# A change to a kernel

A Trainium2 kernel in raw Bass. Each change is traced through the code before it is run; then its result is given, and at the end why.

## The inputs

From the reference program:

~~~python
kernel_name = 'mk_conv_attn_hybrid_d2_conv_nchw512_r2_a7524b'
~~~

The reference program's inputs, by name, type and shape:

~~~text
x: float32 [2, 256, 32, 32]
L0_conv_norm_w: float32 [256]
L0_conv_norm_b: float32 [256]
L0_conv_wq: float32 [256, 256]
L0_conv_bq: float32 [256]
L0_conv_wk: float32 [256, 256]
L0_conv_bk: float32 [256]
L0_conv_wv: float32 [256, 256]
L0_conv_bv: float32 [256]
L0_conv_wp: float32 [256, 256]
L0_conv_bp: float32 [256]
L1_attn_Wq: float32 [256, 256]
L1_attn_bq: float32 [256]
L1_attn_Wk: float32 [256, 256]
L1_attn_bk: float32 [256]
L1_attn_Wv: float32 [256, 256]
L1_attn_bv: float32 [256]
L1_attn_Wo: float32 [256, 256]
L1_attn_bo: float32 [256]
L1_ffn_Wg: float32 [256, 8]
L1_ffn_bg: float32 [8]
L1_ffn_W1: float32 [8, 256, 384]
L1_ffn_b1: float32 [8, 384]
L1_ffn_W2: float32 [8, 384, 256]
L1_ffn_b2: float32 [8, 256]
~~~

## The kernel

This version passes the check below. Parts that the changes do not touch are left out, as marked.

~~~python
from contextlib import ExitStack
import numpy as np
import concourse.bass as bass
from concourse import mybir
ALU = mybir.AluOpType
ACT = mybir.ActivationFunctionType
AX_X = mybir.AxisListType.X
F32 = mybir.dt.float32
F16 = mybir.dt.float16
U32 = mybir.dt.uint32
P = 128
B = 2
C = 256
CC = C // P
N = 1024
NT = N // P
# ... lines 17 to 25 left out
T = B * N
# ... lines 27 to 81 left out
def conv_attn_moe_kernel(nc, g, out):
    with ExitStack() as ctx:
        def sb(name, shape, dt=F32):
            return ctx.enter_context(nc.sbuf_tensor(name, shape, dt))
        def sem(name):
            return ctx.enter_context(nc.semaphore(name))
# ... lines 88 to 95 left out
        ps = ctx.enter_context(nc.psum_tensor("ps", [P, 8, 512], F32))
        psS = ps[:, 0:2, :].rearrange("p a n -> p (a n)")
        psV = ps[:, 2:6, :].rearrange("p a n -> p (a n)").rearrange("p (j c) -> p j c", c=C)
# ... lines 99 to 118 left out
        WQ, WK, WV, WP = range(4)
        prep = sb("prep", [P, 3 * 1024 + 256], F16)
        wpT = view(prep, 0, [CC, C], F32)
        A = [view(prep, 2 + i, [CC, C], F16) for i in range(2)]
        UW = [view(prep, 4 + 1.25 * i, [CC, C + 1], F16) for i in range(2)]
        gq = sb("gq", [P, CC])
        bo16 = [sb(f"bo16_{i}", [1, C], F16)[:, :] for i in "hl"]
# ... lines 126 to 134 stand in the diff
        l0 = sb("l0", [P, 24 * 1024], F16)
        x_sb = [view(l0, 24 * b, [CC, N], F32) for b in range(B)]
        h = [[view(l0, 24 * b + 8 + 4 * i, [CC, N], F16) for i in range(2)] for b in range(B)]
        z = [[view(l0, 24 * b + 16 + 4 * i, [CC, N], F16) for i in range(2)] for b in range(B)]
        bn = sb("bn", [P, B * CC, 2, 6])
        mv = sb("mv", [P, B * CC, 2])
        gn = sb("gn", [P, 8, B * CC])
# ... lines 142 to 146 left out
        uT = sb("uT", [P, 2, C + 1])
        u = [sb(f"u_{i}", [P, 2, C], F16) for i in "hl"]
        sm = sb("sm", [P, 5, B * NT])
        t1 = sb("t1", [P, B, NT, C])
        tst = sb("tst", [P, NT, 6])
# ... lines 152 to 164 left out
        val = [sb(f"val{b}", [P, NT, C]) for b in range(B)]
# ... lines 166 to 188 left out
        def step_fills(n):
            if n + 1 < B * NT:
# ... lines 191 to 197 left out
        for n in range(B * NT):
# ... lines 199 to 212 left out
            return sum(t == RING[f][0] for t, _, _ in RING[:f + 1])
        def high_count(f):
            return sum(hi for _, hi, _ in RING[:f + 1])
        filled, v_taken, a_taken, high_made = sem("filled"), sem("v_taken"), sem("a_taken"), sem("high_made")
        sums_full, sums_taken = sem("sums_full"), sem("sums_taken")
        def fills(name):
            return [f for f, (_, _, n) in enumerate(RING) if n == name]
# ... lines 220 to 225 stand in the diff
        inv32_in, inv_in = sem("inv32_in"), sem("inv_in")
        rows_ready, mean_ready, spread_ready, affine_ready = sem("rows_ready"), sem("mean_ready"), sem("spread_ready"), sem("affine_ready")
        h32_ready, h0_high, h0_low, h1_high, h1_low = sem("h32_ready"), sem("h0_high"), sem("h0_low"), sem("h1_high"), sem("h1_low")
        bias_ready, p_high, p_low, u_ready = sem("bias_ready"), sem("p_high"), sem("p_low"), sem("u_ready")
        var_ready, rstd_ready, xf32_ready, xf_high, xf_ready = (sem(n) for n in ("var_ready", "rstd_ready", "xf32_ready", "xf_high", "xf_ready"))
        spec_ready, peak_ready, exp_ready, weight_ready = (sem(n) for n in ("spec_ready", "peak_ready", "exp_ready", "weight_ready"))
        y_ready, y_high, y_low = sem("y_ready"), sem("y_high"), sem("y_low")
        cx_half, cx_high, cx_low0, cx_low1 = sem("cx_half"), sem("cx_high"), sem("cx_low0"), sem("cx_low1")
        shift_ready = sem("shift_ready")
        yn_ready, bo_high, bo_ready = sem("yn_ready"), sem("bo_high"), sem("bo_ready")
        crossed, wh_ready, vi_weighed = sem("crossed"), sem("wh_ready"), sem("vi_weighed")
        v_step = sem("v_step")
        root_ready = sem("root_ready")
        out_sem = sem("out_sem")
        consts_made = sem("consts_made")
        ACTV = nc.scalar.activation
        V, PL, PE = nc.vector, nc.gpsimd, nc.tensor
        xrows = nc.dram_tensor("token_rows_dram", (T, C), F32).ap()
        yrows = nc.dram_tensor("expert_rows_dram", (2 * T + TILES * P, C), F32).ap()
        late_consts = uT[:, :, :].rearrange("p a c -> p (a c)")
        small_a, small_b = (u[i][:, :, :].rearrange("p a c -> p (a c)").bitcast(F32) for i in range(2))
        const16 = late_consts[:, 0:2 * P + TT].bitcast(F16)
        ident16, before, all_ones, iota128 = (const16[:, k * P:(k + 1) * P] for k in range(4))
# ... lines 249 to 258 left out
        rows = [val[b][:, :, :] for b in range(B)]
# ... lines 260 to 287 left out
        outT = view(l0, 32, [B * CC, N], F32)
        tt = t1[:, :, :, :].rearrange("p b j c -> p (b j) c")
        ffn_in, b1_in, b2_in = sem("ffn_in"), sem("b1_in"), sem("b2_in")
        stage_in = [sem("stage_in0"), sem("stage_in1")]
        we_high, we_low = sem("we_high"), sem("we_low")
        row_out = sem("row_out")
        gate_ready, gexp_ready, choice_ready, perm_part, idx_ready, where_ready = (
            sem(n) for n in ("gate_ready", "gexp_ready", "choice_ready", "perm_part", "idx_ready", "where_ready"))
        gates_ready, weighed, pool_added, pool_combined = sem("gates_ready"), sem("weighed"), sem("pool_added"), sem("pool_combined")
        POOL_PAIRS, TURN_ORDER = (1, 5), (0, 2, 1, 3, 4, 6, 5, 7)
        OUT_PAIRS = ((0, 1), (2, 3), (6,), (4, 5), (7,))
        hot_ready, hot_weighed, hot_chosen = sem("hot_ready"), sem("hot_weighed"), sem("hot_chosen")
        gathered = [sem(f"gathered{k}") for k in range(6)]
        scattered = [sem(f"scattered{k}") for k in range(4)]
        first_copied, second_copied = sem("first_copied"), sem("second_copied")
        x_turned, xt_high, xt_low, hid_full, gelu_done, hid_high, hid_low, y_full, y_taken = (
            sem(n) for n in ("x_turned", "xt_high", "xt_low", "hid_full", "gelu_done", "hid_high", "hid_low", "y_full", "y_taken"))
        y_in = [[sem(f"y{c + 1}_in{q}") for q in range(8)] for c in range(2)]
        combined, out_turned, out_taken, last_taken = sem("combined"), sem("out_turned"), sem("out_taken"), sem("last_taken")
# ... lines 307 to 309 left out
            return ps[:, n, :].rearrange("p (k t) -> p k t", k=CC)
        block = ctx.enter_context(nc.Block())
        @block.sync
        def _(sp):
            for b in range(B):
                for k in range(CC):
# ... lines 316 to 322 stand in the diff
            for i, name in enumerate(["inv_hi", "inv_lo"]):
                sp.dma_start(inv[i][:, :], g[name]).then_inc(inv_in, 16)
            sp.wait_ge(sums_full, B * NT)
            sp.dma_start(inv32, g["inv_f32"]).then_inc(inv32_in, 16)
            sp.dma_start(wg_sb[:, :, :], g["L1_ffn_Wg"].rearrange("(k p) e -> p k e", p=P)).then_inc(ffn_in, 16)
            for e in range(E):
                sp.dma_start(b1_sb[:, E - 1 - e, :], g["L1_ffn_b1"][e].rearrange("(k p) -> p k", p=P), allow_slow_non_contiguous=True).then_inc(b1_in, 16)
            def stage_load(n):
                if n == 0:
                    sp.wait_ge(filled, FIRST[f"U{B * NT - 1}"] + 1)
# ... lines 333 to 338 left out
            sp.wait_ge(sums_full, B * NT)
            sp.wait_ge(u_ready, B * NT)
# ... lines 341 to 344 left out
            sp.wait_ge(spec_ready, B)
            for e in range(E):
                sp.dma_start(b2_all[:, E - 1 - e, :], g["L1_ffn_b2"][e].partition_broadcast(P)).then_inc(b2_in, 16)
            for b in range(B):
# ... lines 349 to 361 left out
                sp.wait_ge(out_taken, 1 + max(TURN_ORDER.index(q) for q in pairs))
                if TURN_ORDER[-1] in pairs:
                    sp.wait_ge(last_taken, 1)
                sp.dma_start(out[b].rearrange("(k p) a b -> p k (a b)", p=P)[:, :, of], outT[:, b * CC:(b + 1) * CC, of]).then_inc(out_sem, 16)
            sp.wait_ge(out_sem, 16 * len(OUT_PAIRS))
        @block.gpsimd
# ... lines 368 to 374 stand in the diff
                pool.dma_start(qkv_row[:, n * C:(n + 1) * C], g[f"L1_attn_{name}"].rearrange("(a n) -> a n", a=1)).then_inc(late_in, 16)
            pool.wait_ge(consts_made, 2)
            def group_root(b):
                wait_taken(pool, fills(f"gn{b}")[1])
                PL.tensor_tensor(gn[:, 3, b * CC:(b + 1) * CC], gn[:, 5, b * CC:(b + 1) * CC], half_neg[:, 0:CC], ALU.pow).then_inc(root_ready, 1)
            group_root(0)
# ... lines 381 to 385 left out
            for n in range(B * NT):
                if n == 2:
                    group_root(1)
                if n in (4, 5):
                    k = n - 4
                    pool.wait_ge(h1_high, k + 1)
                    PL.tensor_tensor(h[1][1][:, k, :], h32[:, k, :], h[1][0][:, k, :], ALU.subtract).then_inc(h1_low, 1)
                pool.wait_ge(p_high, n + 1)
# ... lines 394 to 400 stand in the diff
                o = (n % 2) * 2 * CC * H
                PL.tensor_tensor(experts[:, E - 1 - n // 2, o + CC * H:o + 2 * CC * H], stage[n % 2],
                                 experts[:, E - 1 - n // 2, o:o + CC * H], ALU.subtract).then_inc(we_low, 1)
            def cross_products(b):
                for half in range(2):
                    wait_taken(pool, fills(f"Q{b}")[NT * (half + 1) - 1])
                    a = slice(2 * half, 2 * half + 2)
                    for n, (qi, ki) in enumerate([(1, 0), (0, 1)]):
                        PL.tensor_tensor(cross_pool[b][n][:, a, :], qk[:, qi::2, 0:C][:, a, :], qk[:, ki::2, C:2 * C][:, a, :], ALU.mult).then_inc(crossed, 1)
            def weigh_imaginary(b):
                pool.wait_ge(wh_ready, b + 1)
                vi = val[b][:, 1::2, :].rearrange("p a (h d) -> p a h d", d=DK)
                for n, row in enumerate((4, 3)):
                    w = wh[:, row, :].rearrange("p (a h) -> p a h", h=HEADS).unsqueeze(3).to_broadcast([P, 4, HEADS, DK])
# ... lines 415 to 439 left out
            pool.wait_ge(row_out, 16 * B)
# ... lines 441 to 452 left out
            for n, q in enumerate(POOL_PAIRS):
                pool.wait_ge(weighed, n + 1)
                js = slice(2 * q, 2 * q + 2)
                PL.tensor_tensor(ygot[:, 0, js, :], ygot[:, 0, js, :], ygot[:, 1, js, :], ALU.add).then_inc(pool_added, 1)
                pool.wait_ge(pool_added, n + 1)
                PL.tensor_tensor(tt[:, js, :], tt[:, js, :], ygot[:, 0, js, :], ALU.add).then_inc(pool_combined, 1)
        @block.scalar
        def _(act):
            for n, name in enumerate(["wq", "wk", "wv", "wp"]):
                act.dma_start(wraw[:, n, :].rearrange("p (k c) -> p k c", k=CC),
                              g[f"L0_conv_{name}"].rearrange("(k p) c -> p k c", p=P)).then_inc(w_in, 16)
            for n, name in enumerate(["Wq", "Wk", "Wv", "Wo"]):
                act.dma_start(wraw[:, 4 + n, :].rearrange("p (k c) -> p k c", k=CC),
                              g[f"L1_attn_{name}"].rearrange("(k p) c -> p k c", p=P)).then_inc(aw_in, 16)
            def make_high(f, dst, src, **kw):
                act.wait_ge(filled, f + 1)
                ACTV(dst, src, ACT.Identity, **kw).then_inc(high_made, 1)
            def take(f, dst, src, **kw):
                act.wait_ge(filled, f + 1)
                ACTV(dst, src, ACT.Identity, **kw).then_inc(a_taken, 1)
            def attn_weight_high(w):
                f = FIRST[f"attnW{w}"]
                dst = woW[0][:, :, :] if w == 3 else qkvW[0][:, :, w * C:(w + 1) * C]
                make_high(f, dst, bank(f).rearrange("p (k c) -> p k c", k=CC))
            def normalise(b):
# ... lines 478 to 480 left out
                for k in range(CC):
                    q = b * CC + k
                    ACTV(h32[:, k, :], x_sb[b][:, k, :], ACT.Identity, bias=gn[:, 7, q:q + 1],
                         scale=gn[:, 6, q:q + 1]).then_inc(h32_ready, 1)
            def z_high(b, m, half):
                wait_taken(act, FIRST["small"])
                f = FIRST[f"G{b}_{m}_{half}"]
                make_high(f, z[b][0][:, m, half * 512:(half + 1) * 512], bank(f), bias=gq[:, m:m + 1])
            def x_high(b, m):
# ... lines 490 to 497 stand in the diff
            def xf_hi_part(b, i):
                act.wait_ge(xf32_ready, 2 * b + i + 1)
                part = slice(4 * i, 4 * i + 4)
                ACTV(xf[0][:, part, :], xf32[b][:, part, :], ACT.Identity).then_inc(xf_high, 1)
            def take_qkv(b, chunks=range(NT)):
                for k in range(2 * chunks[0], 2 * chunks[-1] + 2):
# ... lines 504 to 508 left out
            def delays(b):
                act.wait_ge(peak_ready, b + 1)
                ACTV(dspace[b][2][0:HEADS, :], dspace[b][0][0:HEADS, :], ACT.Exp, bias=top[:, 16:17], scale=1.0 / (N * DK)).then_inc(exp_ready, 1)
            def y_hi(b):
                for i in range(2):
                    act.wait_ge(y_ready, 2 * b + i + 1)
                    ACTV(Y[0][:, i::2, :], Y32[:, i::2, :], ACT.Identity).then_inc(y_high, 1)
            def cx_hi(b):
                wait_taken(act, FIRST[f"I{b}"] + 1)
                ACTV(cx[0][:, 0, :], cx32[:, 0, :], ACT.Identity).then_inc(cx_high, 1)
                for i, half in enumerate((slice(0, HALF), slice(HALF, N))):
# ... lines 520 to 523 left out
                    ACTV(cx[0][:, 1, half], cx32[:, 1, half], ACT.Identity).then_inc(cx_high, 1)
            def expert_high(n):
                act.wait_ge(stage_in[n % 2], 16 * (n // 2 + 1))
                if n == 0:
                    act.wait_ge(sums_full, B * NT)
# ... lines 529 to 535 left out
                ACTV(experts[:, E - 1 - n // 2, o:o + CC * H], stage[n % 2], ACT.Identity).then_inc(we_high, 1)
            def normal_rows(b):
                act.wait_ge(shift_ready, b + 1)
                for j in range(NT):
                    last = ACTV(rows[b][:, j, :], t1[:, b, j, :], ACT.Identity, bias=trs[:, 2, j:j + 1], scale=trs[:, 1, j:j + 1])
                last.then_inc(yn_ready, 1)
            def turned_tokens(b, parts=range(4)):
                for k in parts:
                    f = fills(f"YT{b}")[k]
                    take(f, tT[b][:, :, k * 2 * P:(k + 1) * 2 * P], bank(f).rearrange("p (k t) -> p k t", k=CC))
            normalise(0)
            f = FIRST["A"]
            make_high(f, A[0].rearrange("p k c -> p (k c)"), bank(f), scale=ATT_SCALE)
            f = FIRST["UW"]
# ... lines 550 to 575 stand in the diff
                if n == 7:
# ... lines 577 to 592 stand in the diff
            take_qkv(0, range(6, NT))
            out_bias_high()
            x_high(1, 0)
            x_high(1, 1)
            delays(0)
            take_qkv(1, range(5))
            y_hi(0)
# ... lines 600 to 619 left out
            ACTV(gt[:, 1, :], gt[:, 0, :], ACT.Exp).then_inc(gexp_ready, 1)
            act.wait_ge(hot_ready, 1)
            for c in range(2):
                last = ACTV(onehot_t[:, c * TT:(c + 1) * TT, TILES:], hot[:, c * TT:(c + 1) * TT, :], ACT.Identity, scale=float(c + 1))
# ... lines 624 to 626 left out
            def take_gathered(s):
# ... lines 628 to 630 left out
                ACTV(xT[0][:, s % 3, :], psx[s % 2], ACT.Identity).then_inc(xt_high, 1)
            def hidden_values(s):
# ... lines 633 to 636 left out
                for m in range(HC):
                    last = ACTV(hf[:, s % 3, m * P:(m + 1) * P], psh[s % 2][:, m * P:(m + 1) * P], ACT.Gelu,
                                bias=b1_sb[:, bass.ds(e, 1), m])
# ... lines 640 to 643 left out
                ACTV(hh[0][:, s % 3, :], hf[:, s % 3, :], ACT.Identity).then_inc(hid_high, 1)
# ... lines 645 to 649 left out
            def weigh(q):
                for c in range(2):
                    act.wait_ge(y_in[c][q], 16)
                    for j in (2 * q, 2 * q + 1):
                        last = ACTV(ygot[:, c, j, :], ygot[:, c, j, :], ACT.Identity, scale=gt[:, 2 + c, j:j + 1])
# ... lines 655 to 657 left out
            for n, q in enumerate(TURN_ORDER):
# ... lines 659 to 662 left out
                ACTV(out_part(q)[:, ks, :], out_bank(n)[:, ks, :], ACT.Identity).then_inc(out_taken, 1)
        @block.vector
        def _(dve):
            steps = [0]
            def step(ins):
                steps[0] += 1
                ins.then_inc(v_step, 1)
                dve.wait_ge(v_step, steps[0])
# ... lines 671 to 679 left out
            def channel_stats(b):
                for q in range(b * CC, (b + 1) * CC):
                    dve.wait_ge(x_in[q], 16)
                    for s in range(2):
                        last = V.bn_stats(bn[:, q, s, :], x_sb[b][:, q % CC, s * 512:(s + 1) * 512])
# ... lines 685 to 687 left out
            def group_mean(b):
                q = slice(b * CC, (b + 1) * CC)
                f = fills(f"gn{b}")[0]
                full(f)
                V.tensor_copy(gn[:, 1, q], bank(f)[:, 0:CC]).then_inc(v_taken, 1)
                wait_taken(dve, f)
                step(V.tensor_tensor(gn[:, 2, q], mv[:, q, 0], gn[:, 1, q], ALU.subtract))
                step(V.tensor_tensor(gn[:, 4, q], gn[:, 2, q], gn[:, 2, q], ALU.mult))
                V.tensor_tensor(gn[:, 4, q], gn[:, 4, q], mv[:, q, 1], ALU.add).then_inc(spread_ready, 1)
            def group_scale(b):
                f = fills(f"gn{b}")[1]
                full(f)
# ... lines 700 to 706 stand in the diff
                V.tensor_tensor(gn[:, 7, q], cols[:, NB, :], gn[:, 2, q], ALU.subtract).then_inc(affine_ready, 1)
            channel_stats(0)
            group_mean(0)
            f = FIRST["wpT"]
            full(f)
            V.tensor_copy(wpT.rearrange("p k c -> p (k c)"), bank(f)).then_inc(v_taken, 1)
            group_scale(0)
            group_affine(0)
            for k in range(CC):
                dve.wait_ge(h32_ready, k + 1)
# ... lines 717 to 737 left out
            def z_low(b, m, half):
                f = FIRST[f"G{b}_{m}_{half}"]
                s = slice(half * 512, (half + 1) * 512)
                low(f, z[b][1][:, m, s], bank(f), z[b][0][:, m, s], scalar=gq[:, m:m + 1], op0=ALU.add)
            def take_values(n):
                f = FIRST[f"U{n}"]
                full(f)
                V.tensor_tensor(uT[:, n % 2, :], bank(f)[:, 0:C + 1], ub_all, ALU.add).then_inc(v_taken, 1)
            def score_max(n):
                wait_taken(dve, FIRST[f"U{n}"])
                dve.wait_ge(s_full, n + 1)
                r = uT[:, n % 2, C:C + 1]
                step(V.reduce_max(sm[:, 0, n:n + 1], psS, AX_X))
                step(V.tensor_tensor(sm[:, 1, n:n + 1], sm[:, 0, n:n + 1], r, ALU.add))
                V.tensor_tensor(sm[:, 2, n:n + 1], r, sm[:, 1, n:n + 1], ALU.subtract).then_inc(bias_ready, 1)
            def weigh_values(n):
                dve.wait_ge(s_exp, n + 1)
                V.reciprocal(sm[:, 4, n:n + 1], sm[:, 3, n:n + 1]).then_inc(recip_ready, 1)
            def weigh_low(n):
                dve.wait_ge(recip_ready, n + 1)
                dve.wait_ge(u_high, n + 1)
                if n >= 2:
# ... lines 760 to 771 stand in the diff
                return last
            def token_variance():
                for j in range(NT):
                    last = V.bn_aggr(tmv[:, j, :], tst[:, j, :])
                step(last)
                V.tensor_scalar(trs[:, 0, :], tmv[:, :, 1], EPS_TOK, None, ALU.add).then_inc(var_ready, 1)
            def token_stats(b, done=0):
                step(token_moments(b, range(done, NT)))
                token_variance()
            def norm_shift():
                dve.wait_ge(rstd_ready, 1)
                V.scalar_tensor_tensor(out=trs[:, 2, :], in0=tmv[:, :, 0], scalar=-1.0, in1=trs[:, 1, :],
                                       op0=ALU.mult, op1=ALU.mult).then_inc(xshift_ready, 1)
            def token_norm(b):
                dve.wait_ge(rstd_ready, b + 1)
                for j in range(NT):
                    last = V.tensor_scalar(xn[:, j, :], t1[:, b, j, :], tmv[:, j, 0:1], trs[:, 1, j:j + 1],
                                           ALU.subtract, ALU.mult)
                step(last)
            def token_shift(b):
                dve.wait_ge(rstd_ready, B + b + 1)
                V.scalar_tensor_tensor(out=trs[:, 2, :], in0=tmv[:, :, 0], scalar=-1.0, in1=trs[:, 1, :],
                                       op0=ALU.mult, op1=ALU.mult).then_inc(shift_ready, 1)
            def fold_odd(b):
                V.tensor_tensor(xf32[b][:, 0:4, :], xn[:, 0:4, :], xn[:, 4:8, :], ALU.subtract)
            def fold_sum(b):
                V.tensor_tensor(fold[b], xn[:, 0:4, :], xn[:, 4:8, :], ALU.add).then_inc(xf32_ready, 1)
            def fold_even(b):
                x32 = xf32[b]
                dve.wait_ge(xf32_ready, 2 * b + 1)
                V.tensor_tensor(x32[:, 4:6, :], fold[b][:, 0:2, :], fold[b][:, 2:4, :], ALU.subtract)
                V.tensor_tensor(x32[:, 6:8, :], fold[b][:, 0:2, :], fold[b][:, 2:4, :], ALU.add).then_inc(xf32_ready, 1)
            def xf_low(b, i):
                part = slice(4 * i, 4 * i + 4)
                dve.wait_ge(xf_high, 2 * b + i + 1)
                V.tensor_tensor(xf[1][:, part, :], xf32[b][:, part, :], xf[0][:, part, :], ALU.subtract).then_inc(xf_ready, 1)
            def x_low(b, m, k):
                f = fills(f"D{b}_{m}")[k]
                s = slice(k * 512, (k + 1) * 512)
                low(f, xhat[1][:, m, s], bank(f), xhat[0][:, m, s])
            def cross_spectrum(b, halves=range(2)):
                for half in halves:
                    wait_taken(dve, fills(f"Q{b}")[NT * (half + 1) - 1])
                    a, ah = slice(2 * half, 2 * half + 2), slice(2 * half * HEADS, (2 * half + 2) * HEADS)
                    for n, (qi, ki) in enumerate([(0, 0), (1, 1)]):
                        pr = prod[b][n][:, a, :]
                        step(V.tensor_tensor(pr, qk[:, qi::2, 0:C][:, a, :], qk[:, ki::2, C:2 * C][:, a, :], ALU.mult))
                        V.tensor_reduce(cs[:, n, ah], pr.rearrange("p a (h d) -> p (a h) d", d=DK), AX_X, ALU.add)
                    for n in range(2):
                        dve.wait_ge(crossed, 4 * b + 2 * half + n + 1)
                        last = V.tensor_reduce(cs[:, 2 + n, ah], cross_pool[b][n][:, a, :].rearrange("p a (h d) -> p (a h) d", d=DK), AX_X, ALU.add)
# ... lines 823 to 827 left out
                V.tensor_tensor(spec[:, 0, :], rr, cs[:, 4, :], ALU.add)
# ... lines 829 to 831 left out
                V.tensor_tensor(spec[:, 1, :], cs[:, 7, :], cs[:, 5, :], ALU.add).then_inc(spec_ready, 1)
            def delays(b):
# ... lines 834 to 839 left out
                V.tensor_tensor(ep[:, 0, :], ev[:, 0, :], bank(fe)[hs, 0:QUARTER], ALU.add)
# ... lines 841 to 843 left out
                V.tensor_tensor(corr[:, 0:HALF], ep.rearrange("p a b -> p (a b)"), bank(fo)[hs, :], ALU.add)
# ... lines 845 to 855 left out
            def w_fold(b):
# ... lines 857 to 863 left out
                step(V.tensor_tensor(sums, w[:, 0:2 * q], w[:, 2 * q:4 * q], ALU.add))
                V.tensor_tensor(fd[:, 2 * q:3 * q], sums[:, 0:q], sums[:, q:2 * q], ALU.subtract)
                step(V.tensor_tensor(fd[:, 3 * q:4 * q], sums[:, 0:q], sums[:, q:2 * q], ALU.add))
# ... lines 867 to 872 left out
            def apply_delays(b):
# ... lines 874 to 883 left out
                step(V.tensor_tensor(w[3], w[2], w[1], ALU.add))
                def wide(ap):
                    return ap.unsqueeze(3).to_broadcast([P, 4, HEADS, DK])
# ... lines 887 to 897 left out
                V.tensor_tensor(yi, pr[1], heads(prod_pool[b][1]), ALU.add).then_inc(y_ready, 1)
# ... lines 899 to 901 left out
            def inverse(b, ms=range(CC)):
                for m in ms:
# ... lines 904 to 908 left out
                    V.tensor_tensor(ehalf[b][:, m, QUARTER:HALF], e0, bank(fe)[:, 0:QUARTER], ALU.add)
# ... lines 910 to 913 left out
                    first = V.tensor_tensor(cx32[:, m, 0:HALF], ee, bank(fo), ALU.add)
# ... lines 915 to 919 left out
                for i, half in enumerate((slice(0, HALF), slice(HALF, N))):
                    dve.wait_ge(cx_high, 3 * b + 2 + i)
                    V.tensor_tensor(cx[1][:, 1, half], cx32[:, 1, half], cx[0][:, 1, half], ALU.subtract).then_inc(cx_low1, 1)
            def add_attention(b, stats=False):
                for j in range(NT):
                    f = fills(f"O{b}")[j]
                    full(f)
                    V.scalar_tensor_tensor(out=t1[:, b, j, :], in0=bank(f)[:, 0:C], scalar=1.0 / (N * SPEC_SCALE),
                                           in1=t1[:, b, j, :], op0=ALU.mult, op1=ALU.add).then_inc(v_taken, 1)
                    if stats and j:
                        wait_taken(dve, fills(f"O{b}")[j - 1])
                        V.bn_stats(tst[:, j - 1, :], t1[:, b, j - 1, :])
                wait_taken(dve, f)
            def gate_take(b):
                for half, f in enumerate(fills(f"gate{b}")):
# ... lines 935 to 938 left out
            def gate_order(b):
                js = slice(b * NT, (b + 1) * NT)
                step(V.tensor_tensor(sc[:, js, :], sc[:, js, :], trs[:, 1, :].unsqueeze(2).to_broadcast([P, NT, E]), ALU.mult))
                step(V.tensor_tensor(sc[:, js, :], sc[:, js, :], bg_all[:, :].unsqueeze(1).to_broadcast([P, NT, E]), ALU.add))
# ... lines 943 to 952 left out
            def route():
# ... lines 954 to 957 left out
                for c in range(2):
                    last = V.tensor_tensor(by_tile(oh[:, c, :]), iota8.unsqueeze(1).to_broadcast([P, TT, E]),
                                           by_tile(chosen)[:, :, c].unsqueeze(2).to_broadcast([P, TT, E]), ALU.is_equal)
                step(last)
                V.tensor_tensor(oh[:, 2, :], oh[:, 0, :], oh[:, 1, :], ALU.add).then_inc(choice_ready, 1)
# ... lines 963 to 965 left out
                step(V.tensor_tensor_scan(upto, scan_mask, count, 0.0, ALU.mult, ALU.add))
                V.tensor_tensor(off, upto, count, ALU.subtract)
                step(V.tensor_tensor(by_expert(prods), by_expert(upto)[:, :, TT - 1].unsqueeze(2).to_broadcast([P, E, TT]),
                                     thresholds.unsqueeze(1).to_broadcast([P, E, TT]), ALU.is_gt))
                step(V.tensor_reduce(cum[:, 0, :], by_expert(prods), AX_X, ALU.add))
                step(V.tensor_tensor_scan(cum[:, 1, :], scan_mask[:, 1:1 + E], cum[:, 0, :], 0.0, ALU.mult, ALU.add))
                step(V.tensor_tensor(cum[:, 2, :], cum[:, 1, :], cum[:, 0, :], ALU.subtract))
                step(V.scalar_tensor_tensor(out=by_expert(off), in0=cum[:, 2, :].unsqueeze(2).to_broadcast([P, E, TT]), scalar=float(P),
                                            in1=by_expert(off), op0=ALU.mult, op1=ALU.add))
                step(V.tensor_tensor(by_tile(upto), off.rearrange("p (e j) -> p j e", e=E), by_tile(bank(f)[:, 0:TT * E]), ALU.add))
# ... lines 976 to 979 left out
                step(V.tensor_reduce(slot[:, 0, :], oh32.rearrange("p c (j e) -> p (c j) e", e=E), AX_X, ALU.add))
# ... lines 981 to 984 left out
                V.tensor_tensor(hot, iota_tile.unsqueeze(1).to_broadcast([P, 2 * TT, TILES]),
                                     slot[:, 2, :].unsqueeze(2).to_broadcast([P, 2 * TT, TILES]), ALU.is_equal).then_inc(hot_ready, 1)
                dve.wait_ge(hot_ready, 1)
                V.tensor_tensor(onehot_t[:, :, 0:TILES], hot, token_id.unsqueeze(2).to_broadcast([P, 2 * TT, TILES]), ALU.mult).then_inc(hot_weighed, 1)
                for q in range(0, 2 * TT, 8):
                    V.tensor_tensor(onehot_p[:, q:q + 8, :], iota128.unsqueeze(1).to_broadcast([P, 8, P]),
                                    slot[:, 1, q:q + 8].unsqueeze(2).to_broadcast([P, 8, P]), ALU.is_equal).then_inc(perm_part, 1)
# ... lines 992 to 997 left out
                step(V.tensor_tensor(after, iota_tile[0:1, :].unsqueeze(2).to_broadcast([1, TILES, E]),
                                     cum[0:1, 1, :].unsqueeze(1).to_broadcast([1, TILES, E]), ALU.is_ge))
                step(V.tensor_reduce(at_row[0:1, 0, :], after, AX_X, ALU.add))
                step(V.tensor_scalar(at_row[0:1, 1, :], at_row[0:1, 0, :], -1.0, float(E - 1), ALU.mult, ALU.add))
# ... lines 1002 to 1004 left out
                step(V.scalar_tensor_tensor(out=pf[:, 3, :], in0=pf[:, 1, :], scalar=float(T), in1=pf[:, 0, :], op0=ALU.mult, op1=ALU.add))
                step(V.tensor_tensor(pf[:, 4, :], pf[:, 2, :], spare_row, ALU.mult))
                step(V.scalar_tensor_tensor(out=pf[:, 2, :], in0=pf[:, 3, :], scalar=float(T), in1=pf[:, 4, :], op0=ALU.subtract, op1=ALU.add))
                V.tensor_copy(idx[:, 1, :], pf[:, 2, :]).then_inc(idx_ready, 1)
                dve.wait_ge(gexp_ready, 1)
                step(V.tensor_scalar(gt[:, 3, :], gt[:, 1, :], 1.0, None, ALU.add))
# ... lines 1011 to 1034 left out
            def take_result(s):
# ... lines 1036 to 1039 left out
                V.tensor_tensor(ysb[:, s % 4, :], psy[s % 2], b2_all[:, bass.ds(e, 1), :].rearrange("p a c -> p (a c)"), ALU.add).then_inc(y_taken, 1)
            def combine():
                for q in range(8):
                    if q in POOL_PAIRS:
                        continue
                    for c in range(2):
                        dve.wait_ge(y_in[c][q], 16)
                        for j in (2 * q, 2 * q + 1):
                            last = V.scalar_tensor_tensor(out=tt[:, j, :], in0=ygot[:, c, j, :], scalar=gt[:, 2 + c, j:j + 1],
                                                          in1=tt[:, j, :], op0=ALU.mult, op1=ALU.add)
                        if c == 0:
                            step(last)
                    last.then_inc(combined, 1)
                dve.wait_ge(out_turned, 9)
                V.tensor_copy(out_part(TURN_ORDER[-1])[:, 1, :], out_bank(0)[:, 1, :]).then_inc(last_taken, 1)
            f = FIRST["UW"]
            low(f, UW[1][:, :, 0:C], bank(f).rearrange("p (k c) -> p k c", k=CC), UW[0][:, :, 0:C])
            z_low(0, 0, 0)
            z_low(0, 1, 0)
# ... lines 1059 to 1099 stand in the diff
                if n == 7:
# ... lines 1101 to 1117 stand in the diff
            fold_even(1)
            xf_low(1, 0)
            xf_low(1, 1)
            cross_spectrum(0)
            for m in range(CC):
                for k in range(2):
                    x_low(1, m, k)
# ... lines 1125 to 1128 left out
            V.tensor_tensor(wg_sb[:, :, :], wg_sb[:, :, :], bank(f)[:, 0:E].unsqueeze(1).to_broadcast([P, CC, E]), ALU.subtract).then_inc(v_taken, 1)
# ... lines 1130 to 1136 left out
            for j in range(0, 6):
                V.bn_stats(tst[:, j, :], t1[:, 0, j, :])
            apply_delays(1)
            gate_take(0)
            token_stats(0, 6)
# ... lines 1142 to 1146 left out
            token_stats(1, NT - 1)
# ... lines 1148 to 1166 left out
        def _(pe):
            at = [0]
            def fill(name):
                f = at[0]
                at[0] += 1
                assert RING[f][2] == name
                if f < len(RING0):
                    if RING0[f] in RING0[:f]:
                        wait_taken(pe, f - 2)
                elif f < PHASE2 + 2:
                    wait_taken(pe, f - 2)
                elif f < PHASE2 + 4:
# ... lines 1179 to 1184 stand in the diff
            def product(dst, parts, more=()):
                seq = []
                for (lh, ll), (rh, rl) in parts:
                    seq += [(lh, rh), (lh, rl), (ll, rh)]
                seq += list(more)
                for n, (lhs, rhs) in enumerate(seq):
                    last = PE.matmul(dst, lhs, rhs, start=(n == 0), stop=(n == len(seq) - 1))
# ... lines 1192 to 1213 left out
            for m in range(CC):
                for o in range(CC):
                    last = PE.transpose(dst[:, m * C + o * P:m * C + (o + 1) * P], raw(WP, o)[:, m * P:(m + 1) * P], ident)
            last.then_inc(filled, 1)
            group_spreads(0)
            dst = fill("A")
            for m in range(CC):
# ... lines 1221 to 1227 stand in the diff
                for m in range(CC):
                    for o in range(CC):
                        PE.matmul(dst[:, col + m:col + m + 1], raw(w, o)[:, m * P:(m + 1) * P], cols[:, c, o:o + 1], start=(o == 0), stop=(o == CC - 1))
            for o in range(CC):
                PE.matmul(dst[:, 4:5], cols[:, BQ, o:o + 1].to_broadcast([P, P]), cols[:, BK, o:o + 1], start=(o == 0), stop=(o == CC - 1))
            for o in range(CC):
                last = PE.matmul(dst[:, 8:8 + C], cols[:, BV, o:o + 1].to_broadcast([P, P]), wpT[:, o, :], start=(o == 0), stop=(o == CC - 1))
# ... lines 1235 to 1247 left out
            def scores(n):
                b, i = n // NT, n % NT
                if n >= 1:
                    pe.wait_ge(s_exp, n)
                if i in (0, NT // 2):
                    wait_taken(pe, FIRST[f"G{b}_1_{2 * i // NT}"])
                for half in range(2):
                    last = product(psS[:, half * 512:(half + 1) * 512],
# ... lines 1256 to 1263 stand in the diff
                    for k in range(CC):
                        PE.matmul(psV[:, j, k * P:(k + 1) * P], x_sb[b][:, k, j * P:(j + 1) * P], ident, is_transpose=True,
                                  start=(j % 2 == 0 and k == 0), stop=False, skip_group_check=True)
            def sum_values(n):
                b, i = n // NT, n % NT
                pe.wait_ge(p_low, n + 1)
                pe.wait_ge(u_ready, n + 1)
                for j in range(NT):
                    for l, r in ((0, 0), (0, 1), (1, 0)):
                        last = PE.matmul(psV[:, j, :], Pt[l][:, n % 2, j * P:(j + 1) * P], u[r][:, n % 2, :],
                                         start=False, stop=(i == NT - 1), skip_group_check=True)
                last.then_inc(sums_full, 1)
# ... lines 1276 to 1280 left out
            def spectra_even(b, m):
                pe.wait_ge(xf_ready, 2 * b + 2)
                cs_ = slice(m * P, (m + 1) * P)
                dst = fill(f"D{b}_{m}")
                for which in range(2):
                    last = product(dst[:, which * QUARTER:(which + 1) * QUARTER],
# ... lines 1287 to 1293 stand in the diff
                        more = [(dc_row[:, :], qkv_row[:, lo:lo + n])] if j == 6 else []
                        product(fill(f"Q{b}")[:, 0:n], [(hl(xhat, S, k, slice(j * P, (j + 1) * P)), hl(qkvW, S, k, slice(lo, lo + n))) for k in range(CC)],
                                more).then_inc(filled, 1)
            def correlate(b):
                pe.wait_ge(inv32_in, 16)
                pe.wait_ge(spec_ready, b + 1)
# ... lines 1300 to 1347 left out
            def turn_tokens(b, k):
                wait_taken(pe, fills(f"O{b}")[2 * k + 1])
                dst = fill(f"YT{b}")
                for m in range(CC):
                    for a in range(2):
                        last = PE.transpose(dst[:, m * 2 * P + a * P:m * 2 * P + (a + 1) * P], t1[:, b, 2 * k + a, m * P:(m + 1) * P], ident)
# ... lines 1354 to 1371 left out
            def hidden(s):
# ... lines 1373 to 1376 left out
                for m in range(HC):
                    for n, (l, r, k) in enumerate([(l, r, k) for k in range(CC) for l, r in ((0, 0), (0, 1), (1, 0))]):
# ... lines 1379 to 1384 left out
            def results(s):
# ... lines 1386 to 1389 left out
                for n, (l, r, m) in enumerate([(l, r, m) for m in range(HC) for l, r in ((0, 0), (0, 1), (1, 0))]):
# ... lines 1391 to 1404 left out
            for n in range(B * NT):
                scores(n)
                if n + 1 < B * NT:
# ... lines 1408 to 1434 left out
            sum_values(B * NT - 1)
# ... lines 1436 to 1492 left out
            for n, q in enumerate(TURN_ORDER):
# ... lines 1494 to 1505 left out
_INS = ['x', 'L0_conv_norm_w', 'L0_conv_norm_b', 'L0_conv_wq', 'L0_conv_bq', 'L0_conv_wk', 'L0_conv_bk',
        'L0_conv_wv', 'L0_conv_bv', 'L0_conv_wp', 'L0_conv_bp', 'L1_attn_Wq', 'L1_attn_bq', 'L1_attn_Wk',
        'L1_attn_bk', 'L1_attn_Wv', 'L1_attn_bv', 'L1_attn_Wo', 'L1_attn_bo', 'L1_ffn_Wg', 'L1_ffn_bg',
        'L1_ffn_W1', 'L1_ffn_b1', 'L1_ffn_W2', 'L1_ffn_b2']
def kernel(**inputs):
# ... lines 1511 to 1520 left out
    out = nc.dram_tensor("out_0_dram", (B, C, 32, 32), _mybir.dt.float32, kind="ExternalOutput").ap()
# ... lines 1522 to 1524 left out
~~~

## The check

Each version is built for the chip and then run in the instruction-level simulator with its race detector on. The run must end, and the outputs must be finite and agree with the reference within bounds. A version can fail by a data race, a semaphore race, a deadlock, NaN or inf, wrong values, a read of memory that it has not written, or a refusal by the build. The simulator fills memory that was never written with NaN and refuses most reads of bytes that still belong to an earlier tile.

## Change 1, to the kernel above

~~~diff
--- before.py
+++ after.py
@@ -126,9 +126,8 @@
         ub_all = view(late, 16, [C + 1], F32)
         qkvW = [sb(f"qkvW_{i}", [P, CC, 3 * C], F16) for i in "hl"]
         woW = [sb(f"woW_{i}", [P, CC, C], F16) for i in "hl"]
-        cols = sb("cols", [P, 5, CC])
-        NW, NB, BQ, BK, BV = range(5)
-        bp_all = sb("bp_all", [P, C])
+        cols = sb("cols", [P, 6, CC])
+        NW, NB, BQ, BK, BV, BP = range(6)
         bo_row = sb("bo_row", [1, C])
         qkv_row = sb("qkv_row", [1, 3 * C])
         bg_all = sb("bg_all", [P, E])
@@ -220,6 +219,7 @@
         def wait_taken(eng, f):
             eng.wait_ge(v_taken if RING[f][0] == "V" else a_taken, taken_count(f))
         s_full, s_exp = sem("s_full"), sem("s_exp")
+        x_biased, sums_seen = sem("x_biased"), sem("sums_seen")
         recip_ready, u_high, xshift_ready, xn_ready = sem("recip_ready"), sem("u_high"), sem("xshift_ready"), sem("xn_ready")
         x_in = [sem(f"x_in{q}") for q in range(B * CC)]
         w_in, aw_in, small_in, late_in, const_in, fwd_in = sem("w_in"), sem("aw_in"), sem("small_in"), sem("late_in"), sem("const_in"), sem("fwd_in")
@@ -316,7 +316,7 @@
                     sp.dma_start(x_sb[b][:, k, :], g["x"][b].rearrange("(k p) a b -> k p (a b)", p=P)[k]).then_inc(x_in[b * CC + k], 16)
                 if b == 0:
                     sp.dma_start(const[:, :], g["const_f32"]).then_inc(const_in, 16)
-                    for n, name in enumerate(["L0_conv_norm_w", "L0_conv_norm_b", "L0_conv_bq", "L0_conv_bk", "L0_conv_bv"]):
+                    for n, name in enumerate(["L0_conv_norm_w", "L0_conv_norm_b", "L0_conv_bq", "L0_conv_bk", "L0_conv_bv", "L0_conv_bp"]):
                         sp.dma_start(cols[:, n, :], g[name].rearrange("(k p) -> p k", p=P), allow_slow_non_contiguous=True).then_inc(small_in, 16)
             for i, name in enumerate(["fwd_hi", "fwd_lo"]):
                 sp.dma_start(fwd[i][:, :], g[name]).then_inc(fwd_in, 16)
@@ -368,7 +368,6 @@
         def _(pool):
             PL.memset(half_neg[:, :], -0.5).then_inc(consts_made, 1)
             PL.memset(mean_of_all[:, :], 1.0 / C).then_inc(consts_made, 1)
-            pool.dma_start(bp_all[:, :], g["L0_conv_bp"].partition_broadcast(P)).then_inc(late_in, 16)
             pool.dma_start(bo_row[:, :], g["L1_attn_bo"].rearrange("(a n) -> a n", a=1)).then_inc(late_in, 16)
             pool.dma_start(bg_all[:, :], g["L1_ffn_bg"].partition_broadcast(P)).then_inc(late_in, 16)
             for n, name in enumerate(["bq", "bk", "bv"]):
@@ -394,7 +393,7 @@
                 if n >= 2:
                     pool.wait_ge(sums_full, n - 1)
                 PL.tensor_tensor(Pt[1][:, n % 2, :], prob[:, n % 2, :], Pt[0][:, n % 2, :], ALU.subtract).then_inc(p_low, 1)
-                if n == 10:
+                if n == 9:
                     rstd(0)
             def expert_low(n):
                 pool.wait_ge(we_high, n + 1)
@@ -490,8 +489,16 @@
                 for k in range(2):
                     f = fills(f"D{b}_{m}")[k]
                     make_high(f, xhat[0][:, m, k * 512:(k + 1) * 512], bank(f))
+            def with_bias(b, k):
+                act.wait_ge(h32_ready, b * CC + k + 1)
+                ACTV(x_sb[b][:, k, :], x_sb[b][:, k, :], ACT.Identity, bias=cols[:, BP, k:k + 1]).then_inc(x_biased, 1)
+            def take_tokens(b):
+                act.wait_ge(sums_full, NT * (b + 1))
+                for j in range(0, NT, 2):
+                    ACTV(t1[:, b, j:j + 2, :], psV[:, j:j + 2, :], ACT.Identity).then_inc(sums_taken, 1)
             def token_norm():
                 act.wait_ge(xshift_ready, 1)
+                act.wait_ge(sums_taken, NT // 2)
                 for j in range(NT):
                     last = ACTV(xn[:, j, :], t1[:, 0, j, :], ACT.Identity, bias=trs[:, 2, j:j + 1], scale=trs[:, 1, j:j + 1])
                 last.then_inc(xn_ready, 1)
@@ -550,26 +557,30 @@
             make_high(f, UW[0][:, :, 0:C], bank(f).rearrange("p (k c) -> p k c", k=CC))
             z_high(0, 0, 0)
             z_high(0, 1, 0)
+            for k in range(CC):
+                with_bias(0, k)
             for n in range(B * NT):
                 act.wait_ge(bias_ready, n + 1)
                 if n >= 2:
                     act.wait_ge(p_low, n - 1)
                 ACTV(prob[:, n % 2, :], psS, ACT.Exp, bias=sm[:, 2, n:n + 1], accum_out=sm[:, 3, n:n + 1]).then_inc(s_exp, 1)
-                act.wait_ge(s_exp, n + 1)
+                act.wait_ge(recip_ready, n + 1)
                 if n >= 2:
                     act.wait_ge(sums_full, n - 1)
+                ACTV(u[0][:, n % 2, :], uT[:, n % 2, 0:C], ACT.Identity, scale=sm[:, 4, n:n + 1]).then_inc(u_high, 1)
+                act.wait_ge(s_exp, n + 1)
                 ACTV(Pt[0][:, n % 2, :], prob[:, n % 2, :], ACT.Identity).then_inc(p_high, 1)
-                act.wait_ge(recip_ready, n + 1)
-                ACTV(u[0][:, n % 2, :], uT[:, n % 2, 0:C], ACT.Identity, scale=sm[:, 4, n:n + 1]).then_inc(u_high, 1)
                 if n in (1, 2):
                     z_high(0, n - 1, 1)
                 if n == 2:
                     normalise(1)
+                if 3 <= n <= 5:
+                    attn_weight_high(n - 3)
                 if n in (3, 4):
                     act.wait_ge(h32_ready, CC + n - 2)
                     ACTV(h[1][0][:, n - 3, :], h32[:, n - 3, :], ACT.Identity).then_inc(h1_high, 1)
-                if 3 <= n <= 5:
-                    attn_weight_high(n - 3)
+                if n in (4, 5):
+                    with_bias(1, n - 4)
                 if n == 6:
                     z_high(1, 0, 0)
                     z_high(1, 1, 0)
@@ -577,16 +588,19 @@
                     attn_weight_high(3)
                 if n in (8, 9):
                     z_high(1, n - 8, 1)
-                if n == 11:
+                if n == NT:
+                    take_tokens(0)
+                if n == 10:
                     token_norm()
                 if n in (12, 13):
                     xf_hi_part(0, n - 12)
                 if n in (14, 15):
                     x_high(0, n - 14)
             def out_bias_high():
-                act.wait_ge(late_in, 16 * 6)
+                act.wait_ge(late_in, 16 * 5)
                 act.wait_ge(filled, FIRST[f"U{B * NT - 1}"] + 1)
                 ACTV(bo16[0], bo_row[:, :], ACT.Identity, scale=N * SPEC_SCALE).then_inc(bo_high, 1)
+            take_tokens(1)
             take_qkv(0, range(6))
             xf_hi_part(1, 0)
             xf_hi_part(1, 1)
@@ -700,7 +714,7 @@
                 V.tensor_scalar(gn[:, 5, b * CC:(b + 1) * CC], bank(f)[:, 0:CC], EPS_CONV, None, ALU.add).then_inc(v_taken, 1)
             def group_affine(b):
                 q = slice(b * CC, (b + 1) * CC)
-                dve.wait_ge(small_in, 16 * 5)
+                dve.wait_ge(small_in, 16 * 6)
                 dve.wait_ge(root_ready, b + 1)
                 step(V.tensor_tensor(gn[:, 6, q], gn[:, 3, q], cols[:, NW, :], ALU.mult))
                 step(V.tensor_tensor(gn[:, 2, q], gn[:, 1, q], gn[:, 6, q], ALU.mult))
@@ -760,12 +774,12 @@
                     dve.wait_ge(sums_full, n - 1)
                 V.scalar_tensor_tensor(out=u[1][:, n % 2, :], in0=uT[:, n % 2, 0:C], scalar=sm[:, 4, n:n + 1],
                                        in1=u[0][:, n % 2, :], op0=ALU.mult, op1=ALU.subtract).then_inc(u_ready, 1)
-            def take_tokens(b):
+            def sums_moments(b):
                 dve.wait_ge(sums_full, NT * (b + 1))
-                for j in range(0, NT, 2):
-                    V.tensor_tensor(t1[:, b, j:j + 2, :], psV[:, j:j + 2, :],
-                                    bp_all[:, :].unsqueeze(1).to_broadcast([P, 2, C]), ALU.add).then_inc(sums_taken, 1)
-                dve.wait_ge(sums_taken, (NT // 2) * (b + 1))
+                for j in range(NT):
+                    last = V.bn_stats(tst[:, j, :], psV[:, j, :])
+                last.then_inc(sums_seen, 1)
+                dve.wait_ge(sums_seen, b + 1)
             def token_moments(b, js):
                 for j in js:
                     last = V.bn_stats(tst[:, j, :], t1[:, b, j, :])
@@ -1059,41 +1073,39 @@
             take_values(0)
             for n in range(B * NT):
                 if n == NT + 1:
-                    dve.wait_ge(late_in, 16 * 6)
-                    take_tokens(0)
+                    sums_moments(0)
                 score_max(n)
                 if n + 1 < B * NT:
                     take_values(n + 1)
+                if n == 1:
+                    group_mean(1)
+                if n == 2:
+                    group_scale(1)
+                if n == 9:
+                    token_variance()
+                if n == 10:
+                    norm_shift()
+                if n == 11:
+                    dve.wait_ge(xn_ready, 1)
+                    fold_odd(0)
+                if n == 12:
+                    fold_sum(0)
+                if n == 13:
+                    fold_even(0)
+                if n == 14:
+                    xf_low(0, 1)
+                if n == 15:
+                    x_low(0, 0, 1)
+                weigh_values(n)
+                weigh_low(n)
                 if n == 0:
                     channel_stats(1)
                 if n == 2:
-                    group_scale(1)
-                if n in (9, 10):
-                    last = token_moments(0, range(4 * n - 36, 4 * n - 32))
-                if n == 11:
-                    norm_shift()
-                if n == 12:
-                    dve.wait_ge(xn_ready, 1)
-                    fold_odd(0)
-                if n == 13:
-                    fold_even(0)
-                if n == 15:
-                    x_low(0, 0, 1)
-                weigh_values(n)
-                if n == 1:
-                    group_mean(1)
-                if n == 2:
                     group_affine(1)
+                if n in (1, 2):
+                    z_low(0, n - 1, 1)
                 if 3 <= n <= 5:
                     attn_weight_low(n - 3)
-                if n == 10:
-                    step(last)
-                    token_variance()
-                if n == 13:
-                    xf_low(0, 0)
-                weigh_low(n)
-                if n in (1, 2):
-                    z_low(0, n - 1, 1)
                 if n == 6:
                     z_low(1, 0, 0)
                     z_low(1, 1, 0)
@@ -1101,17 +1113,16 @@
                     attn_weight_low(3)
                 if n in (8, 9):
                     z_low(1, n - 8, 1)
-                if n == 12:
-                    fold_sum(0)
                 if n == 13:
-                    xf_low(0, 1)
+                    xf_low(0, 0)
                 if n == 14:
                     x_low(0, 0, 0)
                 if n == 15:
                     x_low(0, 1, 0)
                     x_low(0, 1, 1)
-            take_tokens(1)
-            token_stats(1)
+            sums_moments(1)
+            token_variance()
+            dve.wait_ge(sums_taken, (NT // 2) * B)
             token_norm(1)
             fold_odd(1)
             fold_sum(1)
@@ -1179,6 +1190,7 @@
                     pe.wait_ge(s_exp, B * NT)
                 elif f < PHASE2 + 8:
                     pe.wait_ge(sums_taken, (NT // 2) * B)
+                    pe.wait_ge(sums_seen, B)
                 else:
                     wait_taken(pe, f - 8)
                 return bank(f)
@@ -1221,7 +1233,7 @@
                 for o in range(CC):
                     last = PE.matmul(dst[:, m * C:(m + 1) * C], raw(WQ, o)[:, m * P:(m + 1) * P], raw(WK, o), start=(o == 0), stop=(o == CC - 1))
             last.then_inc(filled, 1)
-            pe.wait_ge(small_in, 16 * 5)
+            pe.wait_ge(small_in, 16 * 6)
             wait_taken(pe, FIRST["wpT"])
             dst = fill("small")
             for col, w, c in ((0, WK, BQ), (2, WQ, BK)):
@@ -1256,8 +1268,10 @@
                                    [(hl(z[b], S, k, slice(i * P, (i + 1) * P)), hl(h[b], S, k, slice(half * 512, (half + 1) * 512))) for k in range(CC)])
                 last.then_inc(s_full, 1)
             def residual(b):
+                pe.wait_ge(x_biased, CC * (b + 1))
                 if b:
                     pe.wait_ge(sums_taken, (NT // 2) * b)
+                    pe.wait_ge(sums_seen, b)
                 else:
                     wait_taken(pe, FIRST["UW"])
                 for j in range(NT):
@@ -1287,7 +1301,7 @@
                                    [(hl(xf, S, 4 + 2 * which + k, cs_), tuple(even(t, which, k) for t in fwd)) for k in range(2)])
                 last.then_inc(filled, 1)
             def project(b, chunks=range(NT)):
-                pe.wait_ge(late_in, 16 * 6)
+                pe.wait_ge(late_in, 16 * 5)
                 wait_taken(pe, fills(f"D{b}_1")[1])
                 for j in chunks:
                     for lo, n in ((0, 512), (512, 256)):
~~~

### Trace

1. Hunks, in order.
- `cols` grows to 6 columns with `BP`; `bp_all` goes.
- New semaphores `x_biased`, `sums_seen`.
- SP loads `L0_conv_bp` into `cols[:, 5, :]`, a sixth `small_in` DMA. The Pool `bp_all` load goes, so `late_in` has five.
- Pool: `rstd(0)` moves from n == 10 to n == 9.
- ACT: new `with_bias` (in place on `x_sb`) and `take_tokens` (`psV` to `t1`); `u[0]` is now written before `Pt[0]`; `token_norm` moves to n == 10; `take_tokens(1)` follows the loop.
- DVE: `sums_moments` (`psV` to `tst`) replaces `take_tokens` and `token_moments`; the loop is reordered.
- PE: `residual` waits on `x_biased` and `sums_seen`; the phase 2 fills wait on `sums_seen`; counts become `small_in` 16*6 and `late_in` 16*5.

2. Counts. `small_in` has 6 DMAs, 96, and both printed waits ask for 96. `late_in` has `bo`, `bg`, `bq`, `bk`, `bv`: 80, and both printed waits ask for 80. Each is the full total, as the Trainium skill's DMA page requires. `bp_all` has no printed reader left. SBUF shrinks by 1024 bytes and grows by 8.

3. A DVE wait on `late_in` left with the old `take_tokens`. Is `bg_all` in `gate_order` still ordered? PE `project` waits for `late_in` at 80 before the Q fills. ACT `take_qkv` follows those fills, and DVE `cross_spectrum` waits for the Q takes before any `gate_order`. The chain covers all five DMAs, so this closes.

4. `with_bias(0, k)` waits for `h32_ready` at k+1, then adds `cols[:, BP, k:k+1]` to `x_sb[0][:, k, :]` on itself. The earlier readers are `channel_stats(0)` and `normalise(0)`. The second is the incrementer of `h32_ready`; the first precedes `affine_ready`. The `cols` bytes were waited for in `group_affine` at 96, before `affine_ready`. For b = 1, `normalise(1)` at n == 2 brings `h32_ready` to 3 and 4; `with_bias(1, 0)` at n == 4 waits for 3, and the next for 4. `residual(b)` waits for `x_biased` 2, then 4. Partition p of column k is channel k*128+p, the layout of `x_sb`, so after the transpose the bias falls on the right token column.

5. Could `residual(0)` deadlock? `with_bias(0, ·)` stands after `z_high(0, 1, 0)`, which needs PE's G0_1_0 fill. A `residual(0)` issued before that fill would hang. Its call lies in left-out lines. It also waits for `UW` to be taken. No printed line shows it before the G fills; this remains a small open risk.

6. New ACT order at trip n: exp (`s_exp` n+1), wait `recip_ready` n+1, write `u[0]`, then `Pt[0]`. At n = 0, DVE `weigh_values(0)` needs only `s_exp` 1, so `recip_ready` arrives. At n = 9 anything DVE does between `score_max` and `weigh_values` must not need ACT's trip 9 tail: `token_variance` needs only DVE. At n = 15 `x_low(0, 0, 1)` needs `x_high(0, 0)` from trip 14. Slot reuse: `u[0][:, n % 2]` and `Pt[0]` wait for `sums_full` n-1, meaning `sum_values(n-2)` has finished; `p_low` n-1 covers Pool. The DVE reader `weigh_low(n-2)` precedes `recip_ready` n+1.

7. Trips 1 and 2. `group_mean(1)` now precedes `weigh_values(1)`. It needs PE's gn1 fill, whose input comes from `channel_stats(1)`, now at the end of trip 0. DVE's take order is still U2, gn1, G0_0_1, so ring counts agree. At n = 2, `group_scale(1)` feeds Pool's `group_root(1)`, which stands before Pool's wait for `p_high` 3. `group_affine(1)` after `weigh_low(2)` feeds `normalise(1)`, which ACT reaches after `u_high` 3. No cycle.

8. Batch 0 tokens. ACT at n = 8 reaches `take_tokens(0)`, waits for `sums_full` 8 and raises `sums_taken` to 4. DVE before `score_max(9)` waits for the same 8, writes `tst`, and raises `sums_seen` to 1. `residual(1)` waits for both, so PE overwrites `psV` only after both readers. `sums_seen` is incremented by the last of eight `bn_stats` in DVE's strict FIFO, and DVE waits for it before `token_variance`.

9. Norm chain. `token_variance` in trip 9 gives `var_ready`; Pool's `rstd(0)` after its trip 9 gives `rstd_ready`; Pool needs `p_high` 10, which needs `recip_ready` 10, issued after `token_variance` without waiting for Pool. `norm_shift` at n = 10 waits for Pool only. ACT `token_norm` ends trip 10 and needs `xshift_ready` and `sums_taken` 4. DVE at n = 11 waits for `xn_ready` before `weigh_values(11)`, and ACT's trip 10 needs nothing from there. `fold_sum` at 12 precedes `xf_hi_part(0, 0)`; `fold_even` at 13 precedes part 1.

10. `xf_low(0, 1)` moves from the end of trip 13 to trip 14, after `score_max(14)` and `take_values(15)`. Is PE held in `spectra_even(0, 0)` before it issues `scores(14)` or U15? ACT consumes D0_0 at n = 14 and DVE its first fill at the end of 14 and its second in trip 15; DVE's take order puts U15 first, and `step_fills` opens with `if n + 1 < B * NT:`. That fits U15 before D0_0. The exact PE lines are left out, so this closes only as far as consumption order shows.

11. Do ACT and DVE read the same PSUM bank unordered? `take_tokens(0)` and `sums_moments(0)` both read banks 2 to 5 once `sums_full` is 8, and no semaphore orders them. The Trainium skill's PSUM page warns that even reads against reads on one bank and quadrant collide on hardware when simultaneous. As a data race the pair is read with read: no value depends on their order. The check described uses a simulator with a race detector; whether it raises read-with-read bank conflicts is not shown. This is the main doubt. `bn_stats` takes one PSUM tensor of 256 fp32, and ACT reads two banks' data per `j` pair into SBUF, both legal.

12. Tail. ACT `take_tokens(1)` precedes `take_qkv(0, …)`. Does PE need a Q take before `sum_values(15)`? Fills PHASE2 and +1 wait two back, +2 and +3 wait for `s_exp` 16, and +4 to +7 wait for `sums_taken` 8, which already follows `sums_full` 16. So none precedes it. `sums_moments(1)` raises `sums_seen` to 2, letting those fills reuse banks 2 to 5 after both readers. DVE waits for `sums_taken` 8 before `token_norm(1)` reads `t1[:, 1]`; that also orders `add_attention(0)`. `trs` rewriting by the second `token_variance` follows `rstd_ready` 1 and `xn_ready` 1.

13. Weighing. Counts, orders and values agree in every printed line. The riskiest new accesses are the two concurrent readers of `psV`: their overwrite is closed by `pe.wait_ge(sums_seen, b)` beside `sums_taken`, while their mutual bank overlap is a hardware hazard that the race detector may or may not report. The unseen PE placement is a lesser doubt. The forecast is a pass, with a PSUM bank conflict as the chief alternative.

Verdict before the run: it passes the check (chance of passing: 68 in 100).

### Result

The version failed with a data race.

~~~text
PsumBankConflict: PSUM bank conflict (core 0): DVE READ(ps) and the earlier Activation READ(ps) both use PSUM bank 2, partitions 0-31, and nothing orders them: the earlier instruction is Activation instruction #59 and engine DVE is only synchronized with Activation instructions through #58.
Prior Instruction I-734 : ACT Activation wait:S[sums_full]>=8 out=[dt.float32@t1_set:[[4096, 128], [1, 512]]] in=[dt.float32@ps_set+1024:[[4096, 128], [1, 512]], 0, 1, 0] func=ActivationFunctionType.Identity  update:S[sums_taken]++1
Current Instruction I-2759 : DVE BNStats wait:S[sums_full]>=8 out=[dt.float32@tst_set:[[48, 128], [1, 6]]] in=[dt.float32@ps_set+1024:[[4096, 128], [1, 256]]] 
~~~

## Trying a fix

Step 11 found it: I-734, the first copy of `take_tokens(0)`, and I-2759, the first `bn_stats` of `sums_moments(0)`, both read bank 2 after only `sums_full` >= 8. `sums_moments(1)` repeats it at 16. DVE must wait for `sums_taken`, 4 then 8.

~~~diff
--- before.py
+++ after.py
@@ -776,4 +776,5 @@
                                        in1=u[0][:, n % 2, :], op0=ALU.mult, op1=ALU.subtract).then_inc(u_ready, 1)
             def sums_moments(b):
+                dve.wait_ge(sums_taken, (NT // 2) * (b + 1))
                 dve.wait_ge(sums_full, NT * (b + 1))
                 for j in range(NT):
~~~

Four ACT copies per batch raise `sums_taken` to 4, then 8, so every DVE read of banks 2 to 5 now follows ACT's. ACT reaches `take_tokens(0)` in trip 8 without anything from DVE's trip 9, and `take_tokens(1)` without anything after DVE's loop, so no cycle appears. PE still waits for both readers. A second fault hidden behind this one, for instance in left-out PE lines, is the remaining risk. Chance of passing: 85 in 100.

The patched version passed the check.

The pass shows that the reported conflict is gone and that the check finds no other fault; the patched version was not run on a chip. The patch cures the fault in both batches, with more order than needed: "must" is too strong, since one wait per bank, or ACT behind DVE, would do. It gives up the overlap of copies and `bn_stats`. "every DVE read of banks 2 to 5" is shown for `sums_moments` only, since the lines that assign the other fills to banks are left out. DVE's later `sums_taken` wait is now redundant.

## Why change 1 failed

Two engines on one PSUM bank and quadrant need an order even when both only read. The Trainium skill's PSUM page reports that ScalarE-read with VectorE-read raised `PSUM_COLLISION`, and that colliding readers mostly got wrong data. A chip can return wrong data when the two overlap, which one shared wait allows (not run on a chip). Before the change DVE alone took the sums, so no second reader existed.

The trace in hindsight. Step 11 reached the exact pair and quoted the hazard, then discounted it: "As a data race the pair is read with read: no value depends on their order." The PSUM page it cites says that colliding reads return wrong data. Together with the two equal `sums_full` waits, that made the pair a fault on the chip before the run, whatever the detector reports. Step 13 still ranked it as a doubt, and its claim that orders agree in every printed line was false for this pair. Step 8 checked PE's overwrite against both readers but not the readers against each other.

Step 11 also misstates the footprint. One `j` pair is 2 × 256 = 512 fp32, one bank and not two, as the printed `[1, 512]` confirms. The doubt of step 5, a `residual(0)` placed too early, did not come true: the patched version keeps the `x_biased` wait in `residual` and passed. The joins on `sums_seen` in steps 8 and 12 and the `token_variance` of step 9 stay as traced.

To carry over. When a change lets a second engine touch a PSUM bank and quadrant, even at other columns and only to read, look for an order between the two accesses, by one wait or a chain of waits: a shared release, or a join before the overwrite, does not keep the two engines off the same bank and quadrant at once.
